# A change to a kernel

A Trainium2 kernel in raw Bass. Each change is traced through the code before it is run; then its result is given, and at the end why.

## The kernel

This version passes the check below. Parts that the changes do not touch are left out, as marked.

~~~python
from contextlib import ExitStack
import concourse.bass as bass
from concourse import mybir
F32 = mybir.dt.float32
F32R = mybir.dt.float32r
BF16 = mybir.dt.bfloat16
I32 = mybir.dt.int32
U8 = mybir.dt.uint8
ALU = mybir.AluOpType
ACT = mybir.ActivationFunctionType
AX_X = mybir.AxisListType.X
P = 128
EPS = 1e-5
MASKED = -4e30
FAR = 99.0
def each(engine, first, end, body):
    if end - first == 1:
        body(first)
    elif end > first:
        with engine.Fori(first, end) as i:
            body(i)
def in_pairs(engine, first, end, body):
    turns = (end - first) // 2
    if turns:
        with engine.Fori(0, turns) as n:
            for u in range(2):
                body(2 * n + (first + u), (first + u) % 2)
    if (end - first) % 2:
        body(end - 1, (end - 1) % 2)
# ... lines 30 to 32 left out
):
    B, SQ, D = x.shape
    SK = ctx.shape[1]
    H = 16
    DH = D // H
    E, _, F = W1.shape
    NT = B * SQ // P
    TB = SQ // P
    C = D // P
    FC = F // P
    HC = H // C
    CTX = B * SK
    SCALE = float(DH) ** -0.5
    HK = H * SK
    CHUNKS, NPAIR = [], 0
# ... lines 48 to 55 left out
    ROWS = 2 * DH
    ONE = 3 * ROWS
    GROUPED = P // ROWS
    BH = B // 2
    WIDE = BH * (DH + 1)
    PER = 512 // WIDE
    SETS = [(n * PER, min((n + 1) * PER, NPAIR)) for n in range(-(-NPAIR // PER))]
    PAIR_OF = [(j, h) for j, (h0, h1, _, _) in enumerate(CHUNKS) for h in range(h0, h1)]
    MID = P
    SHIFTED = 2 * P + SK + 3
# ... lines 66 to 84 stand in the diff
    W2_v = W2.rearrange("e (c p) h -> e p c h", p=P)
    with ExitStack() as stack:
        def sb(name, shape, dt=F32, where=stack):
            return where.enter_context(nc.sbuf_tensor(name, shape, dt))
# ... lines 89 to 91 left out
        x2 = sb("x2", [P, NT, D])
# ... lines 93 to 100 left out
        ones = sb("ones", [P, P], BF16)
        before = sb("before", [P, P], BF16)
        earlier = sb("earlier", [P, E, E])
        iota_i = sb("iota_i", [P, E], I32)
        iota_far = sb("iota_far", [P, E])
        zeros = sb("zeros", [P, D])
# ... lines 107 to 111 left out
        logits = sb("logits", [P, NT, E])
        slot = sb("slot", [P, TOP, NT], I32)
        share = sb("share", [P, TOP, NT])
        phase_of = sb("phase_of", [1, TILES], I32)
        first_tile = sb("first_tile", [1, PH], I32)
        first_half = sb("first_half", [1, PH], I32)
        xrow = sb("xrow", [P, 2, D])
        xT = sb("xT", [P, 2, C, P], F32R)
        xTh, xTl = xT[:, 0], xT[:, 1]
# ... lines 121 to 126 stand in the diff
        gate_r = xrow[0:E, 0, :]
        gateT = a("gateT", [P, C, E])
        headmask = a("headmask", [P, HC])
        headsel = a("headsel", [P, 2])
# ... lines 131 to 137 stand in the diff
        vals = x2[0:SK].rearrange("k t d -> k (t d)")[:, NT * D - B * H * (DH + 1):].rearrange(
            "k (h b d) -> k h b d", b=B, d=DH + 1)
        spread_v = a("spread_v", [P, NPAIR, B, DH + 1])
        early = stage1[:].rearrange("p c f -> p (c f)")
        ctxT = early[:, 0:C * CTX].rearrange("p (c n) -> p c n", c=C)
        wk = early[:, C * CTX:C * CTX + C * D].rearrange("p (c n) -> p c n", c=C)
# ... lines 144 to 161 left out
        lnv2 = a("lnv2", [P, 1])
        r2 = a("r2", [P, 1])
        nw2 = a("nw2", [P, 4])
# ... lines 165 to 175 stand in the diff
        top = sb("top", [P, TOP, NT])
        pick = sb("pick", [P, TOP, NT])
# ... lines 178 to 184 stand in the diff
        etri = sb("etri", [P, E, E])
        ebase = sb("ebase", [P, E])
        starts = sb("starts", [1, PH])
        started = sb("started", [1, TILES, PH - 1])
        phase_f = sb("phase_f", [1, TILES])
        onplace = sb("onplace", [P, TOP, NT, E])
# ... lines 191 to 196 stand in the diff
        p_s3 = ps[:, 2, 0:HG[2] * SK].rearrange("p (h k) -> p h k", k=SK)
        H12 = HG[0] + HG[1]
        BANK_PAIRS = HG[0] // 2
        part_bank = (3, 4, 3)
        p_in = ps[:, 5, 0:D]
        p_l = ps[:, 5, 0:E]
        p_wo = ps[:, 6, 0:D]
        p_o = ps[:, 7, 0:H * (DH + 1)].rearrange("p (h d) -> p h d", d=DH + 1)
        k_banks, v_banks, sel_banks = (0, 1, 2, 7), (0, 1, 2, 0), (3, 4, 6, 7)
        p_h = ps[:, 0:2, :]
# ... lines 207 to 220 stand in the diff
        S = {n: sem(n) for n in names}
        xrow_in = [sem(f"xrow_in{n}") for n in range(2)]
        q_stacked = [sem(f"q_stacked{n}") for n in range(2)]
        g_in = [sem(f"g_in{j}") for j in range(NT // 2)]
        block = stack.enter_context(nc.Block())
        def qrow(t, part, c):
# ... lines 227 to 235 left out
        def met(engine):
            engine.wait_ge(S["zero_set"], 1)
        @block.sync
        def _(sp):
            sp.dma_start(ctx_r[:, 0:NCT - 1, :],
                         ctx_v[0:(NCT - 1) * P, :].rearrange("(t p) d -> p t d", p=P)).then_inc(S["ctx_in"], 16)
            sp.dma_start(ctx_r[0:CTX - (NCT - 1) * P, NCT - 1, :],
                         ctx_v[(NCT - 1) * P:CTX, :]).then_inc(S["ctx_in"], 16)
            sp.dma_start(wk[:], chunked(Wk)).then_inc(S["wk_in"], 16)
            sp.dma_start(xres[:, 0:FIRST, :], x_v[:, 0:FIRST, :]).then_inc(S["x_in0"], 16)
            for dst, src, key in ((wq, Wq, "wq_in"), (wv, Wv, "wv_in")):
                sp.dma_start(dst[:], chunked(src)).then_inc(S[key], 16)
            def keep_x2(t, parity):
                sp.wait_ge(S["x2_ready"], t + 1)
                sp.dma_start(x2[:, bass.ds(t, 1), :].rearrange("p o d -> p (o d)"), x2row[:, parity, :]
                             ).then_inc(S["x2_out"], 16)
            def load_rows(i, parity, kind):
# ... lines 253 to 259 stand in the diff
            def move_keys():
                sp.wait_ge(S["k_zero"], 1)
                sp.wait_ge(S["kT_sb"], 2 * C)
                for g in range(GROUPED):
                    sp.dma_start(stacked(0, g), keys_of(0, g)).then_inc(S["k_stacked"], 16)
                sp.wait_ge(S["kT_lo"], 2 * C)
                for g in range(GROUPED // 2):
                    sp.dma_start(stacked(1, g), keys_of(1, g)).then_inc(S["k_stacked"], 16)
            def move_queries(t, parity):
                sp.wait_ge(S["q_sb"], t + 1)
                met(sp)
                there = q_moved_to[bass.ds(t, 1)].rearrange("o p s c q -> (o p) s c q")
                sp.dma_start(there, qT[:, parity]).then_inc(S["q_moved"], 16)
                if not isinstance(t, int) or t >= 2:
                    sp.wait_ge(S["s_ps"], t - 1)
                sp.wait_ge(S["q_moved"], 16 * t + 16)
                for row, part in enumerate((0, 0, 1)):
                    sp.dma_start(qstack[row * ROWS:(row + 1) * ROWS, parity, :, :, :].bitcast(F32),
                                 there[:, part].rearrange("(g r) c q -> r g c q", r=ROWS)
                                 ).then_inc(q_stacked[parity], 16)
# ... lines 280 to 284 left out
            sp.wait_ge(S["ones_set"], 1)
            move_queries(0, 0)
            for t in range(1, AHEAD):
                move_queries(t, t % 2)
            in_pairs(sp, 0, NA, keep_and_move)
# ... lines 290 to 305 stand in the diff
            in_pairs(sp, R1, TILES, lambda i, parity: load_rows(i, parity, "late"))
            def store_out(t, n):
                sp.dma_start(out_v[:, bass.ds(t, n), :], xres[:, bass.ds(t, n), :]).then_inc(S["out_stored"], 16)
            def store_pair(j):
                sp.wait_ge(S["out_ready"], 2 * j + 2)
                store_out(2 * j, 2)
            each(sp, 0, NT // 2 - 1, store_pair)
            sp.wait_ge(S["out_ready"], NT - 1)
            store_out(NT - 2, 1)
# ... lines 315 to 321 stand in the diff
                pool.dma_start(stage1[:], src).then_inc(S["stage1_in"], 16)
            def load_w2(p, src):
                pool.dma_start(stage2[:], src).then_inc(S["stage2_in"], 16)
            sW1_v, sW2_v = chunked(sW1), chunked(sW2)
            pool.memset(ident[:], 0.0).then_inc(S["consts"], 1)
            pool.memset(ones[:], 1.0).then_inc(S["consts"], 1)
            pool.memset(before[:], 1.0).then_inc(S["consts"], 1)
# ... lines 329 to 332 left out
            pool.iota(iota_i[:], pattern=[[1, E]], base=0, channel_multiplier=0).then_inc(S["consts"], 1)
            pool.wait_ge(S["consts"], 8)
            pool.affine_select(out=ident[:], in_=ident[:], compare_op=ALU.not_equal, fill=1.0, base=0,
                               pattern=[[-1, P]], channel_multiplier=1).then_inc(S["consts"], 1)
            pool.affine_select(out=before[:], in_=before[:], compare_op=ALU.is_gt, fill=0.0, base=0,
                               pattern=[[1, P]], channel_multiplier=-1).then_inc(S["consts"], 1)
            pool.affine_select(out=headmask[:], in_=headmask[:], compare_op=ALU.is_ge, fill=0.0, base=0,
                               pattern=[[-DH, HC]], channel_multiplier=1).then_inc(S["consts"], 1)
            pool.affine_select(out=shifted, in_=shifted, compare_op=ALU.not_equal, fill=1.0, base=MID,
                               pattern=[[-1, SHIFTED]], channel_multiplier=1).then_inc(S["consts"], 1)
            pool.affine_select(out=earlier[:], in_=earlier[:], compare_op=ALU.is_gt, fill=0.0, base=0,
                               pattern=[[1, E], [-1, E]], channel_multiplier=0).then_inc(S["consts"], 1)
            pool.wait_ge(S["consts"], 13)
            pool.affine_select(out=headmask[:], in_=headmask[:], compare_op=ALU.is_ge, fill=0.0, base=DH - 1,
                               pattern=[[DH, HC]], channel_multiplier=-1).then_inc(S["consts"], 1)
            pool.memset(kstack[:].bitcast(F32), 0.0).then_inc(S["k_zero"], 1)
            pool.memset(qstack[:].bitcast(F32), 1.0).then_inc(S["ones_set"], 1)
            pool.wait_ge(S["k_zero"], 1)
            pool.dma_start(kstack[ONE:ONE + 1, :, :], mask.rearrange("b k -> (b k)").unsqueeze(0).unsqueeze(0).to_broadcast(
                [1, PAIRS, CTX])).then_inc(S["mask_in"], 16)
# ... lines 353 to 356 left out
            def key_diag(b, half):
                if b >= 2:
                    pool.wait_ge(S["s_ps"], TB * (b - 1))
                some = slice(half * (GROUPED // 2), (half + 1) * (GROUPED // 2))
# ... lines 361 to 366 left out
                ).then_inc(S["kd_ready"], 1)
            def normal(t):
# ... lines 369 to 371 left out
                pool.tensor_scalar(xn[:, t % 2, :], xres[:, t, :], mv[:, t, 0:1], rstd[:, t:t + 1],
                                   ALU.subtract, ALU.mult).then_inc(S["xn_ready"], 1)
            def add_bo(t0, t1):
                pool.wait_ge(S["bo_scaled"], 1)
                pool.wait_ge(S["xn_ready"], t1)
                pool.tensor_tensor(xres[:, t0:t1, :], xres[:, t0:t1, :],
                                   bo_bc[:].unsqueeze(1).to_broadcast([P, t1 - t0, D]), ALU.add
                                   ).then_inc(S["bo_added"], t1 - t0)
            def normal_two(t):
                pool.wait_ge(S["nw_d"], t + 1)
                if t >= 1:
                    pool.wait_ge(S["x2_ready"], t)
                    pool.wait_ge(S["x2_out"], 16 * t)
# ... lines 385 to 399 left out
            def load_quarter_1(s, src, q):
                pool.dma_start(quarter_1(stage1, q), quarter_1(src, q)).then_inc(S["stage1_in"], 16)
                pool.dma_start(quarter_1(w1h[:, s], q), quarter_1(src, q)).then_inc(S["w1h_in"], 16)
            def load_quarter_2(s, src, q):
                pool.dma_start(quarter_2(stage2, q), quarter_2(src, q)).then_inc(S["stage2_in"], 16)
                pool.dma_start(quarter_2(w2hl[:, s, :, 0:D], q), quarter_2(src, q)).then_inc(S["w2h_in"], 16)
            def split_quarter_1(p, q):
                pool.wait_ge(S["stage1_in"], 64 * p + 64)
                pool.wait_ge(S["w1h_in"], 64 * p + 64)
                pool.tensor_tensor(quarter_1(w1l[:, p], q), quarter_1(stage1, q), quarter_1(w1h[:, p], q).bitcast(F32),
                                   ALU.subtract).then_inc(S["split_w1"], 1)
# ... lines 411 to 432 left out
            def load_b1(s, src):
                pool.dma_start(b1bc[:, bass.ds(s, 1), :].rearrange("p o f -> p (o f)"), src).then_inc(S["b1_in"], 16)
            def load_b2(s, src):
                pool.dma_start(b2bc[:, bass.ds(s, 1), :].rearrange("p o f -> p (o f)"), src).then_inc(S["b2_in"], 16)
# ... lines 437 to 451 left out
            pool.wait_ge(S["zero_set"], 1)
            pool.wait_ge(S["mask_in"], 16)
            pool.wait_ge(S["sel_set"], 1)
            pool.wait_ge(S["k_stacked_pool"], 16 * GROUPED)
            pool.wait_ge(S["k_stacked"], 16 * (GROUPED + GROUPED // 2))
            pool.wait_ge(S["k_stacked_act"], 16 * (GROUPED // 2))
# ... lines 458 to 461 left out
            pool.tensor_tensor(bo_bc[:], bo_bc[:], tgate[:, 0:1].to_broadcast([P, D]), ALU.mult).then_inc(S["bo_scaled"], 1)
# ... lines 463 to 466 left out
            first_w1, first_w2 = W1_v[0], W2_v[0]
            def step(t):
# ... lines 469 to 492 left out
                if 9 <= t < 13:
                    load_quarter_1(1, first_w1, t - 9)
                    split_quarter_2(0, t - 9)
# ... lines 496 to 527 stand in the diff
                met(pool)
                pool.wait_ge(S["h_add"], halves)
                load_hi1(s, here[0])
                load_b1(s, bias[0])
# ... lines 532 to 542 left out
                ready_2(p)
            pool.wait_ge(S["tables_set"], 1)
            with pool.Fori(2, E) as p:
                phase(p, p % 2, expert_b(p - 1), (expert_w1(p - 1), expert_w2(p - 1)), (expert_w1(p), expert_w2(p)))
# ... lines 547 to 557 stand in the diff
            mm = nc.tensor.matmul
            pe.wait_ge(S["consts"], 9)
            pe.wait_ge(S["zero_set"], 1)
            pe.wait_ge(S["ctx_in"], 32)
            for k in range(NCT):
                n = min(P, CTX - k * P)
# ... lines 564 to 589 left out
            def place_values(half):
                pe.wait_ge(S["v_sb"], BH // 2 * (half + 1))
                for n, (q0, q1) in enumerate(SETS):
                    if half:
                        pe.wait_ge(S["v_spread_act" if n < 2 else "v_spread"], n % 2 + 1)
                    for q in range(q0, q1):
                        j, h = PAIR_OF[q]
                        at = MID + j * P - h * SK
# ... lines 598 to 607 left out
            def turn_rows(i, parity):
                pe.wait_ge(xrow_in[parity], 8 * (i - parity) + 16)
# ... lines 610 to 618 left out
            def up(i, p, s):
                pe.wait_ge(S["w1_ready"], p + 1)
                pe.wait_ge(S["xT_lo"], i + 1)
                for n in range(2):
                    if not isinstance(i, int) or i >= 1:
                        pe.wait_ge(S["h_add"], 2 * i - 1 + n)
                    part = lambda w, c: w[:, bass.ds(s, 1), c, n * (F // 2):(n + 1) * (F // 2)].rearrange(
# ... lines 626 to 631 left out
            def down(i, p, s):
# ... lines 633 to 635 left out
                for c in range(FC):
                    if c % (FC // 2) == 0:
                        pe.wait_ge(S["hT_lo"], 2 * i + 1 + c // (FC // 2))
                    part = lambda n: w2hl[:, bass.ds(s, 1), c, 0:n].rearrange("p o f -> p (o f)")
# ... lines 640 to 654 left out
            def scores(t, parity):
                if not isinstance(t, int) or t >= 1:
                    pe.wait_ge(S["p_sub"], t)
                pe.wait_ge(q_stacked[parity], 48 * (t // 2) + 48)
                b = t // TB
                pe.wait_ge(S["kd_ready"], 2 * b + 2)
# ... lines 661 to 680 left out
            def attend(t, j0, j1):
# ... lines 682 to 688 left out
                for j in range(j0, j1):
                    h0, h1, at, n = CHUNKS[j]
# ... lines 691 to 707 left out
            def turn_x2(t, parity):
                pe.wait_ge(S["x2_ready"], t + 1)
                for c in range(C):
                    last = nc.tensor.transpose(p_in[:, c * P:(c + 1) * P], x2row[:, parity, c * P:(c + 1) * P], ident[:])
                last.then_inc(S["x2T_ps"], 1)
            def route_logits(t):
                pe.wait_ge(S["x2T_sb"], t + 1)
# ... lines 715 to 723 stand in the diff
                if known and t == 0:
                    pe.wait_ge(S["gate_w_in"], 16)
                    pe.wait_ge(S["q_sb"], 3)
                    turn_gate()
                if ok(t + 1):
                    scores(t + 1, 1 - parity)
# ... lines 730 to 733 left out
                if known and t == NT - 1:
                    pe.wait_ge(S["l_sb"], t - 3)
# ... lines 736 to 742 left out
                if ok(t - 3):
                    if ok(t - 4):
                        pe.wait_ge(S["l_sb"], t - 3)
                    elif not known or t >= 3:
                        pe.wait_ge(S["q_sb"], t + 3)
# ... lines 748 to 753 left out
                if ok(t + 3):
                    if ok(t - 3):
                        pe.wait_ge(S["x2T_sb"], t - 2)
                    if known and t == 0:
                        pe.wait_ge(S["gT_sb"], 1)
                    queries(t + 3)
                if ok(t - 1):
                    project(t - 1)
# ... lines 762 to 767 stand in the diff
            pe.wait_ge(S["wq_in"], 16)
            queries(0)
            pe.wait_ge(S["wv_in"], 16)
            values((0, 1))
            pe.wait_ge(S["q_sb"], 1)
# ... lines 773 to 780 left out
            pe.wait_ge(S["q_sb"], 2)
            norm_in(2, 0, p_in)
            queries(2)
            pe.wait_ge(S["v_sb"], B // 2)
# ... lines 785 to 790 left out
            for t in range(3):
                step(t, t % 2)
            step(3, 1)
# ... lines 794 to 806 stand in the diff
                if isinstance(i, int) and i >= R1:
                    return PH - 1, (PH - 1) % 2
                p = pe.value_load(phase_of[0:1, bass.ds(i, 1)], min_val=0, max_val=PH - 1)
                return p, p % 2
            def tile(i, parity, now=None, last=None, between=None):
                known = isinstance(i, int)
                turn_hidden(i - 1)
                if not known or i < TILES:
                    up(i, *(now or phase_at(i)))
                if between:
                    between()
                if not known or i < TILES - 1:
                    turn_rows(i + 1, 1 - parity)
# ... lines 820 to 826 stand in the diff
            in_pairs(pe, R0 + 1, TILES - 1, tile)
            tile(TILES - 1, (TILES - 1) % 2)
            tile(TILES, TILES % 2)
        @block.scalar
        def _(act):
# ... lines 832 to 845 left out
            def deviations(part, t0, t1):
                act.wait_ge(S["ln_mv"], t1)
                act.activation(lnv[:, t0:t1], mv[:, t0:t1, 1], ACT.Ln, bias=eps[:, 0:1]).then_inc(S["ln_log"], 1)
                act.wait_ge(S["ln_log"], part + 1)
                act.activation(rstd[:, t0:t1], lnv[:, t0:t1], ACT.Exp, scale=-0.5).then_inc(S["ln_rstd"], 1)
            def norm_in(t, bank=p_wo):
                act.wait_ge(S["xnT_ps"], t + 1)
                act.activation(xnT[:].rearrange("p c q -> p (c q)"), bank, ACT.Copy).then_inc(S["xnT_sb"], 1)
# ... lines 854 to 861 left out
            def exponent(t):
                act.wait_ge(S["p_sub"], t + 1)
                act.activation(front[:, 0:H * SK], front[:, 0:H * SK], ACT.Exp, scale=SCALE).then_inc(S["p_exp"], 1)
# ... lines 865 to 877 left out
            def turned_x2(t):
# ... lines 879 to 881 left out
                act.activation(x2T[:].rearrange("p c q -> p (c q)"), p_in, ACT.Copy).then_inc(S["x2T_sb"], 1)
# ... lines 883 to 897 left out
            def step(t):
# ... lines 899 to 963 left out
            def store_y(i):
                act.wait_ge(S["y_sum"], i + 1)
                act.dma_start(y_v[bass.ds(i - R0, 1)].rearrange("o p d -> (o p) d"), yrow[:]).then_inc(S["y_stored"], 16)
            def tile(i, store=False):
                known = isinstance(i, int)
                if not known or i >= 1:
                    hidden_hi(i - 1)
                if store:
                    store_y(i - 2)
                if not known or i < TILES:
                    gelu(i)
                if not known or i < TILES - 1:
                    rows_hi(i + 1)
            tile(0)
            tile(1)
            act.wait_ge(S["share_in"], 1)
            act.activation(lead[:, 1, :], lead[:, 0, :], ACT.Tanh, scale=0.5).then_inc(S["share_tanh"], 1)
# ... lines 981 to 986 left out
        def _(dve):
            tt, ts, stt = dve.tensor_tensor, dve.tensor_scalar, dve.scalar_tensor_tensor
            dve.memset(zeros[:], 0.0).then_inc(S["zero_set"], 1)
# ... lines 990 to 994 left out
            ts(iota_far[:], iota_i[:], -FAR, None, ALU.add).then_inc(S["far_set"], 1)
# ... lines 996 to 1008 left out
            def keys_lo(m):
                dve.wait_ge(S["kT_sb"], m + 1)
                n, co = m // C, m % C
                part = slice(n * CTX // 2, (n + 1) * CTX // 2)
                stt(kT[:, 1, co, part], ps[:, k_banks[m], 0:CTX // 2], bkT[:, co:co + 1],
                    kT[:, 0, co, part].bitcast(F32), ALU.add, ALU.subtract).then_inc(S["kT_lo"], 1)
            def values(n):
                src = ps[0:SK, v_banks[n], :]
                dve.wait_ge(S["v_ps"], n + 1)
                tt(vals[:, :, 2 * n:2 * n + 2, 0:DH].rearrange("k h b d -> k b h d"),
                   src.rearrange("k (b h d) -> k b h d", b=2, d=DH),
                   bv_bc[0:SK, :].rearrange("k (h d) -> k h d", d=DH).unsqueeze(1).to_broadcast([SK, 2, H, DH]),
                   ALU.add).then_inc(S["v_sb"], 1)
            def newton(part, t0, t1):
                dve.wait_ge(S["ln_rstd"], part + 1)
                n = 4 * part
                tt(nw[:, 0, t0:t1], rstd[:, t0:t1], rstd[:, t0:t1], ALU.mult).then_inc(S["ln_newton"], 1)
# ... lines 1026 to 1029 left out
                ts(nw[:, 2, t0:t1], nw[:, 1, t0:t1], -0.5, 1.5, ALU.mult, ALU.add).then_inc(S["ln_newton"], 1)
                dve.wait_ge(S["ln_newton"], n + 3)
                tt(rstd[:, t0:t1], rstd[:, t0:t1], nw[:, 2, t0:t1], ALU.mult).then_inc(S["ln_newton"], 1)
# ... lines 1033 to 1042 left out
            def queries_lo(t):
# ... lines 1044 to 1047 left out
                last.then_inc(S["q_sb"], 1)
            def score_max(t):
                dve.wait_ge(S["s_ps"], t + 1)
                dve.tensor_reduce(smax[:, 0:H12].rearrange("p (n h) -> p n h", n=2), p_s12, AX_X, ALU.max)
                dve.tensor_reduce(smax[:, H12:H], p_s3, AX_X, ALU.max).then_inc(S["s_max"], 1)
# ... lines 1053 to 1061 left out
            def normalise(t):
                dve.wait_ge(S["pv_part"], 3 * t + 3)
                dve.reciprocal(rsum[:], p_o[:, :, DH]).then_inc(S["o_sum"], 1)
# ... lines 1065 to 1067 left out
                tt(o_n[:].rearrange("p (h d) -> p h d", d=DH), p_o[:, :, 0:DH],
                   rsum[:].unsqueeze(2).to_broadcast([P, H, DH]), ALU.mult).then_inc(S["o_norm"], 1)
            def residual(t):
# ... lines 1071 to 1074 left out
                stt(row(xres, t), p_wo, tgate[:, 0:1], row(xres, t), ALU.mult, ALU.add).then_inc(S["x1_mid"], 1)
# ... lines 1076 to 1084 left out
            def rows_lo(i):
                dve.wait_ge(S["xT_hi"], i + 1)
                tt(xTl, p_x, xTh.bitcast(F32), ALU.subtract).then_inc(S["xT_lo"], 1)
            def hidden_lo(i):
                for n in range(2):
                    dve.wait_ge(S["hT_hi"], 2 * i + n + 1)
                    part = slice(n * (FC // 2), (n + 1) * (FC // 2))
                    tt(hTl[:, part, :], p_hT[:, n, :, :], hTh[:, part, :].bitcast(F32), ALU.subtract
                       ).then_inc(S["hT_lo"], 1)
            def add_b1(i, s):
                for n in range(2):
                    dve.wait_ge(S["h_ps"], 2 * i + n + 1)
                    tt(hid[:, n, :], p_h[:, n, :],
                       b1bc[:, bass.ds(s, 1), n * (F // 2):(n + 1) * (F // 2)].rearrange("p o f -> p (o f)"),
                       ALU.add).then_inc(S["h_add"], 1)
# ... lines 1100 to 1105 stand in the diff
                    keep_logits(t - 4)
                if isinstance(t, int) and t == NT - 1:
                    rows_lo(0)
                if isinstance(t, int) and t == NT:
# ... lines 1110 to 1120 left out
                if isinstance(t, int) and t == 0:
                    dve.wait_ge(S["x_in2"], 16)
                    statistics(NT // 2, 3 * NT // 4)
                if isinstance(t, int) and t == 1:
                    statistics(3 * NT // 4, NT)
# ... lines 1126 to 1131 stand in the diff
            dve.wait_ge(S["x_in0"], 16)
            statistics(0, FIRST)
            moments(0, FIRST)
# ... lines 1135 to 1163 left out
            norm_in(3)
            dve.wait_ge(S["gate_tanh"], 1)
            dve.wait_ge(S["gT_ps"], 1)
# ... lines 1167 to 1196 stand in the diff
                tt(ysum[:], p_y[:, 0:D], row(b2bc, s), ALU.add).then_inc(S["y_mid"], 1)
                dve.wait_ge(S["y_mid"], i + 1)
                if kind == "routed":
                    if not isinstance(i, int) or i > R0:
                        dve.wait_ge(S["y_stored"], 16 * (i - R0))
                if kind == "late" and i == R1:
                    dve.wait_ge(S["y_stored"], 16 * NR)
                tt(yrow[:], p_y[:, D:2 * D], ysum[:], ALU.add).then_inc(S["y_sum"], 1)
# ... lines 1205 to 1211 left out
            def phase_at(i):
# ... lines 1213 to 1216 left out
                return dve.value_load(phase_of[0:1, bass.ds(i, 1)], min_val=0, max_val=PH - 1) % 2
            def combine(t):
                dve.wait_ge(g_in[t // 2], 16 * 2 * TOP)
                dve.wait_ge(S["y_done"], min(t + 1, NT - 1))
                for k in range(TOP):
                    if k == 1:
# ... lines 1223 to 1229 stand in the diff
                hidden_lo(i - 1)
                if not known or i < TILES:
                    add_b1(i, phase_at(i) if now is None else now)
                for t in combined[1:]:
                    combine(t - 1)
                if between:
                    between()
                if not known or i < TILES - 1:
                    rows_lo(i + 1)
# ... lines 1239 to 1256 stand in the diff
                then(dve.memset(starts[:], 0.0))
                then(ts(starts[0:1, 1:1 + E], ebase[0:1, :], float(R0), None, ALU.add))
# ... lines 1259 to 1279 stand in the diff
            each(dve, R0 + 2, R1 + 1, lambda i: tile(i, "routed"))
            for i in range(R1 + 1, TILES + 1):
                tile(i, "late", combined=COMBINED[i - R1 - 1])
# ... lines 1283 to 1285 left out
def kernel(**inputs):
# ... lines 1287 to 1296 left out
    shape = inputs["x"].shape
# ... lines 1298 to 1301 left out
~~~

## The check

Each version is built for the chip and then run in the instruction-level simulator with its race detector on. The run must end, and the outputs must be finite and agree with the reference within bounds. A version can fail by a data race, a semaphore race, a deadlock, NaN or inf, wrong values, a read of memory that it has not written, or a refusal by the build. The simulator fills memory that was never written with NaN and refuses most reads of bytes that still belong to an earlier tile.

## Change 1, to the kernel above

~~~diff
--- before.py
+++ after.py
@@ -66,19 +66,22 @@
     assert len(SETS) == 4 and MID + max(j * P - h * SK for j, h in PAIR_OF) + P <= SHIFTED
     assert (P, TB, C, HC * DH) == (128, 2, 2, P) and MASKED * SCALE == -1e30
     TOP = 2
-    NA = NT // 2 + 1
+    NA = 5
     NB = NT - NA
     NR = (TOP * NT * P + E * (P - 1)) // P
     TILES = NA + NR + NB
     R0, R1 = NA, NA + NR
     PH = E + 2
-    rows = nc.dram_tensor("routed_x", (NR * P, D), F32, kind="Internal").ap()
+    CAP = (NT + 1) * P
+    BATCHES = ((0, 8), (8, 12), (12, NT))
+    CHOSEN_AFTER = (11, 15)
+    assert all(BATCHES[n][1] - 1 + 4 == t for n, t in enumerate(CHOSEN_AFTER))
+    rows = nc.dram_tensor("routed_x", (E * CAP, D), F32, kind="Internal").ap()
     routed_y = nc.dram_tensor("routed_y", (NR * P, D), F32, kind="Internal").ap()
     q_moved_to = nc.dram_tensor("moved_q", (NT, P, 2, C, P), F32, kind="Internal").ap()
     x_v = x.rearrange("b (j p) d -> p (b j) d", p=P)
     out_v = out.rearrange("b (j p) d -> p (b j) d", p=P)
     ctx_v = ctx.rearrange("b k d -> (b k) d")
-    rows_v = rows.rearrange("(t p) d -> t p d", p=P)
     y_v = routed_y.rearrange("(t p) d -> t p d", p=P)
     chunked = lambda w: w.rearrange("(c p) n -> p c n", p=P)
     W1_v = W1.rearrange("e (c p) f -> e p c f", p=P)
@@ -121,6 +124,7 @@
         hid = sb("hid", [P, 2, F // 2])
         attn = ExitStack()
         a = lambda name, shape, dt=F32: sb(name, shape, dt, attn)
+        kstack = a("kstack", [P, GROUPED, C, CTX], F32R)
         wq, wo = (a(n, [P, C, D]) for n in ("wq", "wo"))
         bqT, bkT = a("bqT", [P, C]), a("bkT", [P, C])
         bv_bc, bo_bc = a("bv_bc", [P, D]), a("bo_bc", [P, D])
@@ -131,7 +135,6 @@
         NCT = (CTX + P - 1) // P
         front = a("front", [P, NCT * D])
         ctx_r = front[:].rearrange("p (t d) -> p t d", d=D)
-        kstack = a("kstack", [P, GROUPED, C, CTX], F32R)
         kd = a("kd", [P, 2, GROUPED, C, 2, SK], F32R)
         kT = kd[:].rearrange("p n g c h k -> p (n g c h k)").rearrange("p (s c n) -> p s c n", s=2, c=C)
         qstack = a("qstack", [P, 2, GROUPED, C, P], F32R)
@@ -165,11 +168,6 @@
         x2row = a("x2row", [P, 2, D])
         x2T = bv_bc[:].rearrange("p (c q) -> p c q", c=C)
         attn.close()
-        hTh = sb("hTh", [P, FC, P], F32R)
-        hTl = sb("hTl", [P, FC, P], F32R)
-        yrow = sb("yrow", [P, D])
-        ysum = sb("ysum", [P, D])
-        gath = sb("gath", [P, NT, TOP, D])
         TE = [P, NT, E]
         tile_i = sb("tile_i", [1, TILES, PH - 1], I32)
         tile_f = sb("tile_f", [1, TILES, PH - 1])
@@ -178,7 +176,7 @@
         hot = sb("hot", [P, TOP, NT, E])
         rt = sb("rt", TE)
         lg2 = sb("lg2", TE)
-        chosen = sb("chosen", [P, NT + 1, E], BF16)
+        chosen = sb("chosen", [P, NT + len(BATCHES), E], BF16)
         place = sb("place", TE)
         cnt_i = sb("cnt_i", [P, 2, E], I32)
         etiles = sb("etiles", [P, E])
@@ -191,6 +189,21 @@
         posf = sb("posf", [P, TOP, NT])
         lead = sb("lead", [P, 2, NT])
         half = sb("half", [P, 2, NT])
+        run = sb("run", [P, E])
+        slot_f = sb("slot_f", [P, TOP, NT])
+        pad_f = sb("pad_f", [1, E])
+        step_up = sb("step_up", [1, E])
+        limit = sb("limit", [1, 1])
+        ups = sb("ups", [1, TILES, E])
+        src_f = sb("src_f", [1, 2, TILES])
+        y_slot = sb("y_slot", [P, TOP, NT], I32)
+        src_row = sb("src_row", [1, TILES], I32)
+        pad_row = sb("pad_row", [1, E], I32)
+        hTh = sb("hTh", [P, FC, P], F32R)
+        hTl = sb("hTl", [P, FC, P], F32R)
+        yrow = sb("yrow", [P, D])
+        ysum = sb("ysum", [P, D])
+        gath = sb("gath", [P, NT, TOP, D])
         ps = stack.enter_context(nc.psum_tensor("ps", [P, 8, 512], F32))
         HG = (6, 6, 4)
         p_s12 = ps[:, 0:2, 0:HG[0] * SK].rearrange("p n (h k) -> p n h k", k=SK)
@@ -207,14 +220,14 @@
         p_hT = ps[:, 2:4, :].rearrange("p n (c q) -> p n c q", q=P)
         p_y = ps[:, 4, :]
         p_x = ps[:, 5, 0:D].rearrange("p (c q) -> p c q", q=P)
-        p_place = ps[:, 7, 0:(NT + 1) * E].rearrange("p (t e) -> p t e", e=E)
+        p_places = [ps[:, bank, D:D + 9 * E].rearrange("p (t e) -> p t e", e=E) for bank in (5, 5, 7)]
         names = """consts x_in0 x_in1 x_in2 ctx_in wk_in wv_in wq_in wo_in bk_in bq_in mask_in gate_w_in bv_in bo_in zero_set rows_zeroed gate_tanh
             ctxT_ps ctxT_sb kT_ps kT_sb kT_lo gates_in v_ps v_sb gT_ps gT_sb
             ln_stats ln_mv ln_log ln_rstd ln_newton far_set
             k_stacked k_stacked_act k_stacked_pool k_zero ones_set sel_set q_moved kd_ready xn_ready xnT_ps xnT_sb q_ps q_hi q_sb s_ps s_max p_sub p_exp pt_ps pt_sb pv_part v_sel v_spread v_spread_act
             o_sum o_norm oT_ps oT_sb wo_ps x1_mid st2_done mv2_done ln2_log r2_done
             nw_a nw_b nw_c nw_d bo_scaled bo_added x2_ready x2_out x2T_ps x2T_sb l_ps l_sb
-            route tiles_set chosen_set rank_ps share_in share_tanh tables_set slots_set scattered
+            route tiles_set chosen_set rank_ps share_in share_tanh tables_set slots_set pads_set src_set y_slots_set scattered
             stage1_in stage2_in b1_in b2_in w1h_in w2h_in split_w1 split_w2 w1_ready w2_ready
             xT_ps xT_hi xT_lo h_ps h_add h_act hT_ps hT_hi hT_lo y_ps y_mid y_sum y_done y_stored
             g_mid out_ready out_stored""".split()
@@ -253,7 +266,8 @@
                 if not isinstance(i, int) or i >= 2:
                     sp.wait_ge(S["xT_ps"], i - 1)
                 if kind == "routed":
-                    src = rows_v[bass.ds(i - R0, 1)].rearrange("o p d -> (o p) d")
+                    at = sp.value_load(src_row[0:1, bass.ds(i, 1)], min_val=0, max_val=E * CAP - P)
+                    src = rows[bass.ds(at, P), :]
                 else:
                     src = x2[:, bass.ds(i if kind == "early" else i - NR, 1), :].rearrange("p o d -> p (o d)")
                 sp.dma_start(xrow[:, parity, :], src).then_inc(xrow_in[parity], 16)
@@ -290,16 +304,20 @@
             sp.wait_ge(S["x2_out"], 16 * NA)
             load_rows(0, 0, "early")
             load_rows(1, 1, "early")
-            sp.wait_ge(S["zero_set"], 1)
-            SHARE = -(-NR // NB)
             for n in range(NB):
                 keep_x2(NA + n, (NA + n) % 2)
                 if NA + n + AHEAD < NT:
                     move_queries(NA + n + AHEAD, (NA + n + AHEAD) % 2)
-                part = rows_v[n * SHARE:min((n + 1) * SHARE, NR)]
-                sp.dma_start(part.rearrange("t p d -> p t d"), zeros[:].unsqueeze(1).to_broadcast(
-                    [P, part.shape[0], D])).then_inc(S["rows_zeroed"], 16)
-            in_pairs(sp, 2, R0, lambda i, parity: load_rows(i, parity, "early"))
+            load_rows(2, 0, "early")
+            load_rows(3, 1, "early")
+            sp.wait_ge(S["zero_set"], 1)
+            sp.wait_ge(S["pads_set"], 1)
+            for e in range(E):
+                at = sp.value_load(pad_row[0:1, e:e + 1], min_val=0, max_val=E * CAP - P)
+                sp.dma_start(rows[bass.ds(at, P), :], zeros[:]).then_inc(S["rows_zeroed"], 16)
+            in_pairs(sp, 4, R0, lambda i, parity: load_rows(i, parity, "early"))
+            sp.wait_ge(S["src_set"], 1)
+            sp.wait_ge(S["rows_zeroed"], 16 * E)
             sp.wait_ge(S["scattered"], 16 * TOP * NT)
             in_pairs(sp, R0, R1, lambda i, parity: load_rows(i, parity, "routed"))
             sp.wait_ge(S["x2_out"], 16 * NT)
@@ -315,7 +333,6 @@
             sp.wait_ge(S["y_done"], NT)
             store_out(NT - 1, 1)
             sp.wait_ge(S["out_stored"], 16 * (NT // 2 + 1))
-            sp.wait_ge(S["rows_zeroed"], 16 * NB)
         @block.gpsimd
         def _(pool):
             def load_w1(p, src):
@@ -496,32 +513,37 @@
                 if t == 13:
                     pool.wait_ge(S["split_w2"], 4)
                     ready_2(0)
-                if 13 <= t < 15:
+                if t == 12:
+                    pool.wait_ge(S["kd_ready"], 2 * B)
+                    pool.iota(tile_i[:], pattern=[[1, TILES], [0, PH - 1]], base=0, channel_multiplier=0
+                              ).then_inc(S["tiles_set"], 1)
+                if 13 <= t < 17:
                     load_quarter_2(1, first_w2, t - 13)
+                    split_quarter_1(1, t - 13)
+                    for n in range(3):
+                        scatter(0, 3 * (t - 13) + n)
+            def scatter(batch, n):
+                t, k = BATCHES[batch][0] + n // TOP, n % TOP
+                pool.wait_ge(S["slots_set"], batch + 1)
+                pool.wait_ge(S["x2_out"], 16 * (t + 1))
+                pool.indirect_dma_start(
+                    out=rows, out_offset=bass.IndirectOffsetOnAxis(ap=slot[:, k, t:t + 1], axis=0),
+                    in_=x2[:, t, :], in_offset=None).then_inc(S["scattered"], 16)
             for t in range(NT + 2):
                 step(t)
-            load_quarter_2(1, first_w2, 2)
-            load_quarter_2(1, first_w2, 3)
-            for q in range(4):
-                split_quarter_1(1, q)
+            for n in range(12, 16):
+                scatter(0, n)
             pool.wait_ge(S["split_w1"], 8)
             load_w1(2, expert_w1(1))
             ready_1(1)
+            for batch in (1, 2):
+                for n in range(TOP * (BATCHES[batch][1] - BATCHES[batch][0])):
+                    scatter(batch, n)
             for q in range(4):
                 split_quarter_2(1, q)
             pool.wait_ge(S["split_w2"], 8)
             load_w2(2, expert_w2(1))
             ready_2(1)
-            pool.wait_ge(S["l_sb"], NT)
-            pool.iota(tile_i[:], pattern=[[1, TILES], [0, PH - 1]], base=0, channel_multiplier=0).then_inc(S["tiles_set"], 1)
-            pool.wait_ge(S["slots_set"], 1)
-            pool.wait_ge(S["rows_zeroed"], 16 * NB)
-            pool.wait_ge(S["x2_out"], 16 * NT)
-            for t in range(NT):
-                for k in range(TOP):
-                    pool.indirect_dma_start(
-                        out=rows, out_offset=bass.IndirectOffsetOnAxis(ap=slot[:, k, t:t + 1], axis=0),
-                        in_=x2[:, t, :], in_offset=None).then_inc(S["scattered"], 16)
             def phase(p, s, bias, here, ahead):
                 first = pool.value_load(first_tile[0:1, bass.ds(p - 1, 1)], min_val=R0, max_val=R1)
                 halves = pool.value_load(first_half[0:1, bass.ds(p - 1, 1)], min_val=2 * R0, max_val=2 * R1)
@@ -547,11 +569,12 @@
             phase(E, E % 2, expert_b(E - 1), (expert_w1(E - 1), expert_w2(E - 1)), (sW1_v, sW2_v))
             phase(E + 1, (E + 1) % 2, shared_b, (sW1_v, sW2_v), None)
             pool.wait_ge(S["y_stored"], 16 * NR)
+            pool.wait_ge(S["y_slots_set"], 1)
             for t in range(NT):
                 for k in range(TOP):
                     pool.indirect_dma_start(
                         out=gath[:, t, k, :], out_offset=None, in_=routed_y,
-                        in_offset=bass.IndirectOffsetOnAxis(ap=slot[:, k, t:t + 1], axis=0)
+                        in_offset=bass.IndirectOffsetOnAxis(ap=y_slot[:, k, t:t + 1], axis=0)
                     ).then_inc(g_in[t // 2], 16)
         @block.tensor
         def _(pe):
@@ -715,9 +738,25 @@
                 for c in range(C):
                     last = mm(p_l, x2T[:, c, :], gateT[:, c, :], start=c == 0, stop=c == C - 1)
                 last.then_inc(S["l_ps"], 1)
+            def places(n):
+                t0, t1 = BATCHES[n]
+                wide, p_place = t1 - t0, p_places[n]
+                pe.wait_ge(S["chosen_set"], n + 1)
+                if n == 0:
+                    pe.wait_ge(S["q_sb"], NT)
+                if n == 1:
+                    pe.wait_ge(S["x2T_sb"], CHOSEN_AFTER[1] - 1)
+                mm(p_place[:, 0:wide + 1, :], before[:], chosen[:, t0 + n:t1 + n + 1, :], start=True, stop=False)
+                for u in range(wide):
+                    last = mm(p_place[:, u + 1:wide + 1, :], ones[:],
+                              chosen[:, t0 + n + u:t0 + n + u + 1, :].to_broadcast([P, wide - u, E]),
+                              start=False, stop=u == wide - 1)
+                last.then_inc(S["rank_ps"], 1)
             def step(t, parity):
                 known = isinstance(t, int)
                 ok = lambda u: not known or 0 <= u < NT
+                if known and t - 2 in CHOSEN_AFTER:
+                    pe.wait_ge(S["slots_set"], CHOSEN_AFTER.index(t - 2) + 1)
                 if ok(t - 4):
                     pe.wait_ge(S["q_sb"], t + 3 if ok(t + 2) else NT)
                     route_logits(t - 4)
@@ -762,6 +801,8 @@
                 if ok(t):
                     attend(t, 4, 8)
                     attend(t, 8, NCH)
+                if known and t - 1 in CHOSEN_AFTER:
+                    places(CHOSEN_AFTER.index(t - 1))
                 if known and t == NT - 1:
                     up(0, 0, 0)
             norm_in(0, 0, p_in)
@@ -794,13 +835,6 @@
             in_pairs(pe, 4, NT - 4, step)
             for t in range(NT - 4, NT + 4):
                 step(t, t % 2)
-            def places():
-                pe.wait_ge(S["chosen_set"], 1)
-                mm(p_place, before[:], chosen[:], start=True, stop=False)
-                for u in range(NT):
-                    last = mm(p_place[:, u + 1:NT + 1, :], ones[:],
-                              chosen[:, u:u + 1, :].to_broadcast([P, NT - u, E]), start=False, stop=u == NT - 1)
-                last.then_inc(S["rank_ps"], 1)
             def phase_at(i):
                 if isinstance(i, int) and i < R0:
                     return 0, 0
@@ -820,7 +854,7 @@
                 down(i - 1, *(last or phase_at(i - 1)))
             pe.wait_ge(S["l_sb"], NT)
             turn_rows(1, 1)
-            tile(1, 1, (0, 0), (0, 0), places)
+            tile(1, 1, (0, 0), (0, 0), lambda: places(2))
             in_pairs(pe, 2, R0, lambda i, parity: tile(i, parity, (0, 0), (0, 0)))
             pe.wait_ge(S["tables_set"], 2)
             tile(R0, R0 % 2)
@@ -1100,6 +1134,44 @@
             def keep_logits(t):
                 dve.wait_ge(S["l_ps"], t + 1)
                 dve.tensor_copy(row(logits, t), p_l).then_inc(S["l_sb"], 1)
+            n_route = [0]
+            def then(instruction):
+                n_route[0] += 1
+                instruction.then_inc(S["route"], 1)
+                dve.wait_ge(S["route"], n_route[0])
+            def choose(n):
+                t0, t1 = BATCHES[n]
+                some = [P, t1 - t0, E]
+                bc = lambda ap: ap.unsqueeze(2).to_broadcast(some)
+                far = iota_far[:].unsqueeze(1).to_broadcast(some)
+                if n == 0:
+                    dve.wait_ge(S["kd_ready"], 2 * B)
+                    dve.wait_ge(S["far_set"], 1)
+                    dve.memset(chosen[:], 0.0)
+                    dve.memset(run[:], 0.0)
+                dve.wait_ge(S["l_sb"], t1)
+                for k in range(TOP):
+                    lg = (logits, lg2)[k][:, t0:t1, :]
+                    then(dve.tensor_reduce(top[:, k, t0:t1], lg, AX_X, ALU.max))
+                    then(tt(rt[:, t0:t1, :], lg, bc(top[:, k, t0:t1]), ALU.is_equal))
+                    then(tt(rt[:, t0:t1, :], rt[:, t0:t1, :], far, ALU.mult))
+                    then(dve.tensor_reduce(pick[:, k, t0:t1], rt[:, t0:t1, :], AX_X, ALU.min))
+                    then(tt(hot[:, k, t0:t1, :], far, bc(pick[:, k, t0:t1]), ALU.is_equal))
+                    if k == 0:
+                        then(stt(lg2[:, t0:t1, :], hot[:, 0, t0:t1, :], -1e30, logits[:, t0:t1, :], ALU.mult, ALU.add))
+                tt(chosen[:, t0 + n:t1 + n, :], hot[:, 0, t0:t1, :], hot[:, 1, t0:t1, :], ALU.add
+                   ).then_inc(S["chosen_set"], 1)
+            def slots(n):
+                t0, t1 = BATCHES[n]
+                wide, p_place = t1 - t0, p_places[n]
+                dve.wait_ge(S["rank_ps"], n + 1)
+                then(tt(place[:, t0:t1, :], p_place[:, 0:wide, :], run[:].unsqueeze(1).to_broadcast([P, wide, E]), ALU.add))
+                then(tt(run[:], run[:], p_place[:, wide, :], ALU.add))
+                then(tt(onplace[:, :, t0:t1, :], hot[:, :, t0:t1, :],
+                        place[:, t0:t1, :].unsqueeze(1).to_broadcast([P, TOP, wide, E]), ALU.mult))
+                then(dve.tensor_reduce(posf[:, :, t0:t1], onplace[:, :, t0:t1, :], AX_X, ALU.add))
+                then(stt(slot_f[:, :, t0:t1], pick[:, :, t0:t1], float(CAP), posf[:, :, t0:t1], ALU.mult, ALU.add))
+                ts(slot[:, :, t0:t1], slot_f[:, :, t0:t1], FAR * CAP, None, ALU.add).then_inc(S["slots_set"], 1)
             def step(t):
                 ok = lambda u: not isinstance(t, int) or 0 <= u < NT
                 if ok(t - 4):
@@ -1126,6 +1198,10 @@
                     moments(NT // 2, NT)
                 if isinstance(t, int) and t == 2:
                     newton(2, NT // 2, NT)
+                if isinstance(t, int) and t - 1 in CHOSEN_AFTER:
+                    slots(CHOSEN_AFTER.index(t - 1))
+                if isinstance(t, int) and t in CHOSEN_AFTER:
+                    choose(CHOSEN_AFTER.index(t))
             def spread_values(half, n):
                 dve.wait_ge(S["v_sel"], len(SETS) * half + n + 1)
                 dve.tensor_copy(*spread_of(half, n)).then_inc(S["v_spread"], 1)
@@ -1167,30 +1243,11 @@
             dve.tensor_copy(gateT[:], p_in[:, 0:C * E].rearrange("p (c e) -> p c e", e=E)).then_inc(S["gT_sb"], 1)
             for t in range(4):
                 step(t)
-            each(dve, 4, NT - 4, step)
-            for t in range(NT - 4, NT + 4):
+            each(dve, 4, CHOSEN_AFTER[0], step)
+            for t in range(CHOSEN_AFTER[0], NT + 4):
                 step(t)
-            n_route = [0]
-            def then(instruction):
-                n_route[0] += 1
-                instruction.then_inc(S["route"], 1)
-                dve.wait_ge(S["route"], n_route[0])
-            bc = lambda ap: ap.unsqueeze(2).to_broadcast([P, NT, E])
-            far = iota_far[:].unsqueeze(1).to_broadcast([P, NT, E])
-            dve.memset(chosen[:], 0.0)
-            dve.wait_ge(S["l_sb"], NT)
-            dve.wait_ge(S["far_set"], 1)
-            for k in range(TOP):
-                lg = (logits, lg2)[k]
-                then(dve.tensor_reduce(top[:, k, :], lg[:], AX_X, ALU.max))
-                then(tt(rt[:], lg[:], bc(top[:, k, :]), ALU.is_equal))
-                then(tt(rt[:], rt[:], far, ALU.mult))
-                then(dve.tensor_reduce(pick[:, k, :], rt[:], AX_X, ALU.min))
-                then(tt(hot[:, k, :, :], far, bc(pick[:, k, :]), ALU.is_equal))
-                if k == 0:
-                    then(stt(lg2[:], hot[:, 0, :, :], -1e30, logits[:], ALU.mult, ALU.add))
-                    rows_lo(1)
-            tt(chosen[:, 0:NT, :], hot[:, 0, :, :], hot[:, 1, :, :], ALU.add).then_inc(S["chosen_set"], 1)
+            choose(2)
+            rows_lo(1)
             tt(lead[:, 0, :], top[:, 0, :], top[:, 1, :], ALU.subtract).then_inc(S["share_in"], 1)
             def result(i, s, kind):
                 dve.wait_ge(S["y_ps"], i + 1)
@@ -1223,7 +1280,7 @@
                         dve.wait_ge(S["g_mid"], t + 1)
                     stt(xres[:, t, :], gath[:, t, k, :], share[:, k, t:t + 1], xres[:, t, :], ALU.mult, ALU.add
                         ).then_inc(S["g_mid"] if k == 0 else S["out_ready"], 1)
-            COMBINED = ((), (0, 1), (2, 3, 4), (5, 6, 7), (8, 9, 10), (11, 12), (13, 14, 15))
+            COMBINED = ((), (), (0, 1), (2, 3), (4, 5), (6, 7), (8, 9), (), (10, 11), (12, 13), (14, 15))
             assert len(COMBINED) == NB
             def tile(i, kind, now=None, last=None, combined=(), between=None):
                 known = isinstance(i, int)
@@ -1239,18 +1296,15 @@
                 for t in combined[-1:]:
                     combine(t)
                 result(i - 1, phase_at(i - 1) if last is None else last, kind)
-            def slots():
-                dve.wait_ge(S["rank_ps"], 1)
-                then(ts(cnt_i[:, 0, :], p_place[:, NT, :], float(P - 1), None, ALU.add))
+            def counts():
+                slots(2)
+                then(ts(cnt_i[:, 0, :], run[:], float(P - 1), None, ALU.add))
                 then(ts(cnt_i[:, 1, :], cnt_i[:, 0, :], 7, None, ALU.logical_shift_right))
                 then(ts(etiles[:], cnt_i[:, 1, :], 1.0, None, ALU.max))
                 then(tt(etri[:], earlier[:], etiles[:].unsqueeze(1).to_broadcast([P, E, E]), ALU.mult))
                 then(dve.tensor_reduce(ebase[:], etri[:], AX_X, ALU.add))
-                then(stt(place[:], ebase[:].unsqueeze(1).to_broadcast([P, NT, E]), float(P), p_place[:, 0:NT, :],
-                         ALU.mult, ALU.add))
-                then(tt(onplace[:], hot[:], place[:].unsqueeze(1).to_broadcast([P, TOP, NT, E]), ALU.mult))
-                then(dve.tensor_reduce(posf[:], onplace[:], AX_X, ALU.add))
-                dve.tensor_copy(slot[:], posf[:]).then_inc(S["slots_set"], 1)
+                then(stt(pad_f[:], iota_far[0:1, :], float(CAP), run[0:1, :], ALU.mult, ALU.add))
+                ts(pad_row[:], pad_f[:], FAR * CAP, None, ALU.add).then_inc(S["pads_set"], 1)
             def tables():
                 dve.wait_ge(S["tiles_set"], 1)
                 then(dve.tensor_copy(tile_f[:], tile_i[:]))
@@ -1259,21 +1313,35 @@
                 then(dve.memset(starts[0:1, 1 + E:PH], float(R1)))
                 then(ts(first_half[:], starts[:], 2.0, None, ALU.mult))
                 dve.tensor_copy(first_tile[:], starts[:]).then_inc(S["tables_set"], 1)
-            def tile_phases():
                 then(tt(started[:], tile_f[:], starts[0:1, 1:PH].unsqueeze(1).to_broadcast([1, TILES, PH - 1]),
                         ALU.is_ge))
                 then(dve.tensor_reduce(phase_f[:], started[:], AX_X, ALU.add))
                 dve.tensor_copy(phase_of[:], phase_f[:]).then_inc(S["tables_set"], 1)
+            def sources():
+                then(dve.memset(step_up[:], 0.0))
+                then(ts(step_up[0:1, 1:E], etiles[0:1, 0:E - 1], -float(P), float(CAP), ALU.mult, ALU.add))
+                then(ts(limit[:], etiles[0:1, E - 1:E], float(P), float((E - 1) * CAP - P), ALU.mult, ALU.add))
+                then(tt(ups[:], started[0:1, :, 0:E], step_up[:].unsqueeze(1).to_broadcast([1, TILES, E]), ALU.mult))
+                then(dve.tensor_reduce(src_f[:, 0, :], ups[:], AX_X, ALU.add))
+                then(stt(src_f[:, 1, :], tile_f[0:1, :, 0], float(P), src_f[:, 0, :], ALU.mult, ALU.add))
+                then(ts(src_f[:, 0, :], src_f[:, 1, :], -float(R0 * P), None, ALU.add))
+                tt(src_row[:], src_f[:, 0, :], limit[:].to_broadcast([1, TILES]), ALU.min).then_inc(S["src_set"], 1)
+            def y_slots():
+                then(tt(onplace[:], hot[:], ebase[:].unsqueeze(1).unsqueeze(1).to_broadcast([P, TOP, NT, E]), ALU.mult))
+                then(dve.tensor_reduce(slot_f[:], onplace[:], AX_X, ALU.add))
+                stt(y_slot[:], slot_f[:], float(P), posf[:], ALU.mult, ALU.add).then_inc(S["y_slots_set"], 1)
             def shares():
                 dve.wait_ge(S["share_tanh"], 1)
                 for k, sign in ((0, 0.5), (1, -0.5)):
                     then(ts(half[:, k, :], lead[:, 1, :], sign, 0.5, ALU.mult, ALU.add))
                     then(ts(share[:, k, :], half[:, k, :], tgate[:, 1:2], None, ALU.mult))
-            tile(1, "early", 0, 0, between=slots)
+            def late_tables():
+                shares()
+                y_slots()
+            tile(1, "early", 0, 0, between=counts)
             tile(2, "early", 0, 0, between=tables)
-            tile(3, "early", 0, 0, between=tile_phases)
-            tile(4, "early", 0, 0, between=shares)
-            dve.wait_ge(S["tables_set"], 2)
+            tile(3, "early", 0, 0, between=sources)
+            tile(4, "early", 0, 0, between=late_tables)
             each(dve, 5, R0, lambda i: tile(i, "early", 0, 0))
             tile(R0, "early")
             tile(R0 + 1, "routed")
~~~

### Trace

1. Hunks in order.
- Constants: NA 9→5, so NB=11; `rows` grows to E*CAP rows; BATCHES and CHOSEN_AFTER are new.
- `kstack` moves to the front of the attn region. The routing buffers, 11 of them new, come before `hTh`…`gath`.
- `chosen` gets 19 groups. `p_place` becomes three views, in banks 5, 5, 7 from column D.
- sp: routed source from `src_row`; zeroing only pads; new load order.
- pool: earlier iota, quarter splits and scatters; gathers use `y_slot`.
- pe: `places(n)` at steps 12 and 16 and in tile 1.
- dve: `choose`, `slots`, `counts`, `sources`, `y_slots`; one `tables_set` wait removed.

2. Sizes. `COMBINED` runs to 15, so NT=16; TB=2 gives B=8; C=2 gives D=256, and H=16 gives DH=16. CHOSEN_AFTER: 8-1+4=11, 12-1+4=15, as asserted. COMBINED has 11 entries, which is NB. E is not printed. The views need D+9E≤512, so E≤28; E=8 is used for arithmetic (NR=39, TILES=55).

3. Does CAP hold every row? An expert gets at most 2048 rows, since the two picks of a token differ. 2048+128=2176=17*128=CAP. The largest pad start is (E-1)*CAP+2048 = E*CAP-P, exactly the load's bound.

4. Slots. `pick` is e-99; `slot_f = pick*CAP+posf`, then `FAR * CAP` is added: e*CAP+pos. 99*2176=215424 is below 2^24, exact. Pads use `iota_far*CAP+run`, the same form. So pads start just behind the last scattered row.

5. Batch ranks. Batch 0 uses groups 0..7 with zero group 8; batch 1 uses 9..12 and 13; batch 2 uses 14..17 and 18. The first matmul covers wide+1 groups; the ones matmuls add group u to all later ones, so group `wide` is the batch total on every partition. `slots` reads `run` before adding the total, with a route wait between. Correct offsets.

6. Routed sources. `step_up[e]` = CAP - etiles[e-1]*P, summed over started experts, plus (i-R0)*P, gives e*CAP+(j-ebase[e])*P. Tiles beyond the last clamp to (E-1)*CAP+(etiles-1)*P, which is written. An expert with count 0 has one tile, rows 0..127, all pad. Every loaded row has been written. `y_slot` = ebase*P+pos fits `y_v`.

7. Bank 5 at pe step 12. Earlier writers are queries(15), turn_x2(9) and route_logits(8). `places(0)` waits `q_sb` 16. In the same step `wait_ge(S["x2T_sb"], t - 2)`=10 covers ACT's read of turn 9, and `wait_ge(S["l_sb"], t - 3)`=9 covers logits 8. Does the next writer collide with `slots(0)`? Step 13 begins with `slots_set` 1, which follows both PSUM reads in `slots`.

8. Step 16: `places(1)` waits `x2T_sb` 14, covering turn_x2(13); `l_sb` 13 was met before it. Step 17 waits `slots_set` 2. The use of p_x by row tile 0 is over since `up(0,0,0)` at step 15 waited `xT_lo` 1, and that follows `xT_hi`. Bank 7 in tile 1 overlaps p_o's columns 256..271, but `chosen_set` 3 comes from dve after its last `normalise`. Each `start=True` clears bits of the bank only when no other group there is open, because pe issues whole groups. No collision is left.

9. Deadlock at step 12? dve step 11 keeps logits 7, so `l_sb` 8 is met; `choose(0)` signals; pe step 12 ranks; dve step 12 runs `slots(0)`. Pool's first scatter is in step 13. `x2_out` waits reach only 128 for batch 0, and sp keeps rows 5..15 before any `xT_ps` wait. `choose(0)` also needs `kd_ready` 16, and key_diag(7) needs `s_ps` 12, which pe step 10 gives. The pool step that calls key_diag(7) is left out; the printed wait at pool step 12 puts it no later. Whether something in front of it needs dve step 12 cannot be seen.

10. Scatter count. Steps 13..16 issue n=0..11, then 12..15: 16 in batch 0. Batches 1 and 2 issue 8+8. Total 32 = TOP*NT, as sp waits. Batch 2 needs `slots_set` 3 in dve tile 1, from pe tile 1, which needs weight slot 0 only. The W2 splits for slot 1 follow, first needed by `down(R0)` in pe tile R0+1.

11. sp order. load_rows(2) waits `xT_ps` 1 and load_rows(3) waits 2; both turns precede pe tile 1's turn_rows(2). Pads wait `pads_set` in dve tile 1; load 4 follows, needed by pe tile 3. `src_set` arrives in dve tile 3; load 5 is needed in pe tile 4. No circle. `in_pairs(4, 5)` runs only body(4, 0); the routed loop starts with parity 1, matching tile 5.

12. Do pad writes race with scatters? Nothing orders them, while formerly zeroing came first. Their actual rows are disjoint by step 4. Scatters among themselves were never ordered either, also on disjoint rows. The reader waits both `rows_zeroed` 16*E and `scattered` 512. The removed final wait is covered there.

13. Overlay memory. With E=8: three [55,9] buffers 5940 B, hot and onplace 2048, rt/lg2/place 1536, ups 1760, the rest about 2.6 KB; near 13.9 KB. `kstack` is 4*2*8*SK*4 = 256*SK. NCH above 8 means 16*SK>1024, so SK>64 and at least 16.6 KB. The routing buffers stay inside `kstack`, read last by key_diag; `wait_ge(S["kd_ready"], 2 * B)` stands before both dve's memsets and pool's iota. x2T (`bv_bc`) lies behind wq and wo, untouched. `hTh`…`gath` are written only from tile 1 on, when attention is over.

14. Removed dve wait. `phase_of` is now written in tile 2; its value_load comes at tile R0=5. Many `then` waits on later dve instructions of the strict-FIFO engine lie between, so the copy has completed. `run`'s memset is covered likewise by the waits in `choose`. `started` and `phase_f` have waits.

15. Split of slot 1 in steps 13..16 waits `stage1_in` 128; the four loads were issued in steps 9..12. w1l's allocation is left out.

16. Combining. combine(t) needs min(t+1,15) done results. Before COMBINED entry m, 5+m are done: m=9 needs 14 and has 14; m=10 needs 15 and has 15.

17. Operand dims: `ebase` broadcast has three free dims; the slices of `hot` have three at most. DVE reads PSUM as one input only.

18. Weighing. No certain fault appears. The riskiest new access is the ranking in bank 5 amid attention, closed by `q_sb` 16, `x2T_sb` and the `slots_set` wait at the top of the next steps. What stays open is the hidden pool order and how unordered but disjoint DRAM writes are judged. The forecast is a pass.

Verdict before the run: it passes the check (chance of passing: 72 in 100).

### Result

The version passed the check. It also gave the right result on a Trainium2 chip.

## Why change 1 passed

A near version failed with a data race:

~~~text
PsumBankConflict: PSUM bank conflict (core 0): DVE READ(ps) and the earlier PE WRITE(ps) both use PSUM bank 7, partitions 0-31, and nothing orders them: the earlier instruction is PE instruction #662 and engine DVE is only synchronized with PE instructions through #653.
Prior Instruction I-2169 :  PE Matmult out=[dt.float32@ps_set+3936:[[4096, 128], [1, 8]]] in=[dt.bfloat16@chosen_set+56:[[152, 128], [1, 8]], dt.bfloat16@ones_set:[[128, 128], [1, 128]]] start_tensor_calc=False stop_tensor_calc=True tile_size=(128, 128) tile_position=(0, 0)  update:S[rank_ps]++1
[cut]
~~~

From that version to this one:

~~~diff
--- before.py
+++ after.py
@@ -221,5 +221,5 @@
         p_y = ps[:, 4, :]
         p_x = ps[:, 5, 0:D].rearrange("p (c q) -> p c q", q=P)
-        p_place = ps[:, 7, H * (DH + 1) + 16:H * (DH + 1) + 16 + 9 * E].rearrange("p (t e) -> p t e", e=E)
+        p_places = [ps[:, bank, D:D + 9 * E].rearrange("p (t e) -> p t e", e=E) for bank in (5, 5, 7)]
         names = """consts x_in0 x_in1 x_in2 ctx_in wk_in wv_in wq_in wo_in bk_in bq_in mask_in gate_w_in bv_in bo_in zero_set rows_zeroed gate_tanh
             ctxT_ps ctxT_sb kT_ps kT_sb kT_lo gates_in v_ps v_sb gT_ps gT_sb
@@ -741,8 +741,10 @@
             def places(n):
                 t0, t1 = BATCHES[n]
-                wide = t1 - t0
+                wide, p_place = t1 - t0, p_places[n]
                 pe.wait_ge(S["chosen_set"], n + 1)
-                if n:
-                    pe.wait_ge(S["slots_set"], n)
+                if n == 0:
+                    pe.wait_ge(S["q_sb"], NT)
+                if n == 1:
+                    pe.wait_ge(S["x2T_sb"], CHOSEN_AFTER[1] - 1)
                 mm(p_place[:, 0:wide + 1, :], before[:], chosen[:, t0 + n:t1 + n + 1, :], start=True, stop=False)
                 for u in range(wide):
@@ -754,4 +756,6 @@
                 known = isinstance(t, int)
                 ok = lambda u: not known or 0 <= u < NT
+                if known and t - 2 in CHOSEN_AFTER:
+                    pe.wait_ge(S["slots_set"], CHOSEN_AFTER.index(t - 2) + 1)
                 if ok(t - 4):
                     pe.wait_ge(S["q_sb"], t + 3 if ok(t + 2) else NT)
@@ -1160,5 +1164,5 @@
             def slots(n):
                 t0, t1 = BATCHES[n]
-                wide = t1 - t0
+                wide, p_place = t1 - t0, p_places[n]
                 dve.wait_ge(S["rank_ps"], n + 1)
                 then(tt(place[:, t0:t1, :], p_place[:, 0:wide, :], run[:].unsqueeze(1).to_broadcast([P, wide, E]), ALU.add))
~~~

The ranking matmuls now run in the middle of attention, so the easiest place to break was a PSUM bank that another engine is still reading.

In the near version all three batches ranked in bank 7, beside `p_o`. The message's write at `ps_set+3936` is bank 7, column 352. With E=8 (152 = 19·8), that is 272+16+64, the batch total of batch 0, and it raises `rank_ps`. The DVE read is likely `p_o` in `normalise`, which in the printed lines waits for PE only on `pv_part`. The columns are disjoint, yet the bank and quadrant are the same. The Trainium skill's PSUM page says this collides on the chip too. The near version was not run there.

Here `for bank in (5, 5, 7)` puts batches 0 and 1 in bank 5. Before the first matmul, `pe.wait_ge(S["q_sb"], NT)` waits for DVE's work on the last queries. For batch 1, `x2T_sb` 14 waits for ACT's read of `turn_x2(13)`, the last turn before this ranking. Afterwards `slots_set`, waited on at the top of steps 13 and 17, holds PE's next writes behind the DVE reads in `slots`.

Batch 2 may keep bank 7, because `chosen_set` 3 comes from DVE after its last `normalise`.

The trace in hindsight. The forecast was right. Steps 7 and 8 decided it: bank 5 with `q_sb`, `x2T_sb` and `slots_set` around it, then bank 7 only once attention is over.

Step 1 is false in "11 of them new": the list from `run` to `pad_row` holds 10.

Step 7's list of earlier bank 5 writers rests partly on left-out lines. So do step 9's pool order and step 15's `w1l`. Step 13's "SK>64" is inferred from `attend(t, 8, NCH)`; the chunk list is left out.

The pass settles, for the simulator, step 9's doubt about a circle and step 12's doubt about unordered DRAM writes to disjoint rows. The chip run also ended with the right result.

To carry over. When PSUM work is moved into a phase where other engines are active, check every reader of the same bank and quadrant, disjoint columns included. Find the wait before the first write and the wait that holds the next writer behind the last read.
